# A change to a kernel

A Trainium2 kernel in raw Bass. Each change is traced through the code before it is run; then its result is given, and at the end why.

## The kernel

This version passes the check below. Lines that stand in the diff are not repeated here, as marked.

~~~python
from contextlib import ExitStack
import concourse.bass as bass
from concourse import mybir
F32 = mybir.dt.float32
F32R = mybir.dt.float32r
I32 = mybir.dt.int32
U8 = mybir.dt.uint8
ALU = mybir.AluOpType
ACT = mybir.ActivationFunctionType
P = 128
G = 4
HEADS = 8
EPS = 1e-5
# ... lines 14 to 22 stand in the diff
    eng.wait_ge(sem, value)
def hold_for(eng, sem, value, passed):
    if isinstance(value, int):
        return wait(eng, sem, value)
    eng.wait_ge(sem, value)
    eng.sem_inc(passed, 1)
def graph_layer(nc, x, adj, ln1_g, ln1_b, ln2_g, ln2_b, Wq, bq, Wk, bk, Wv, bv, Wo, bo, W1, b1, W2, b2, out):
    B, S, H = x.shape
    FF = W1.shape[1]
    NG = B // G
    D = H // HEADS
    KC = H // P
    FC = FF // P
    R = P // D
    TOK = G * P
    SCALE = float(D) ** -0.5
    assert S == P and D == 32 and TOK == BANK_COLS and KC == 2
    with ExitStack() as ctx:
        def sb(name, shape, dt=F32):
            return ctx.enter_context(nc.sbuf_tensor(name, shape, dt))
        def sem(name):
            return ctx.enter_context(nc.semaphore(name))
        ps = ctx.enter_context(nc.psum_tensor("ps", [P, 8, BANK_COLS], F32))
        w_hi = sb("w_hi", [P, 4, KC, H], F32R)
        w_lo = sb("w_lo", [P, 4, KC, H], F32R)
        w1_hi = sb("w1_hi", [P, KC, FF], F32R)
        w1_lo = sb("w1_lo", [P, KC, FF], F32R)
        w2_hi = sb("w2_hi", [P, FC, H], F32R)
        w2_lo = sb("w2_lo", [P, FC, H], F32R)
        stage_a = sb("stage_a", [P, 4, KC, H])
        stage_b = sb("stage_b", [P, KC, FF])
        stage_c = sb("stage_c", [P, FC, H])
        g1c, b1c, g2c, b2c = (sb(n, [P, KC]) for n in ("g1c", "b1c", "g2c", "b2c"))
        bqkv = sb("bqkv", [P, 3, KC])
        bff = sb("bff", [P, FC])
        qkv_bias = sb("qkv_bias", [P, 3, KC])
        ff_bias = sb("ff_bias", [P, FC])
        v_bias_wide = sb("v_bias_wide", [P, KC, P])
        bo_row = sb("bo_row", [P, H])
        b2_row = sb("b2_row", [P, H])
        o_bias_row = sb("o_bias_row", [P, H])
        ident = sb("ident", [P, P])
        x_in = sb("x_in", [P, G, H])
        adj_in = sb("adj_in", [P, G, S], U8)
        mask = sb("mask", [P, G, S])
        x_res = sb("x_res", [P, G, H])
        x_hat = sb("x_hat", [P, G, H])
        xT_hi = sb("xT_hi", [P, KC, TOK], F32R)
        xT_lo = sb("xT_lo", [P, KC, TOK], F32R)
# ... lines 72 to 84 stand in the diff
        x2 = sb("x2", [P, G, H])
        x2_res = sb("x2_res", [P, G, H])
        x2_hat = sb("x2_hat", [P, G, H])
        x2T_hi = sb("x2T_hi", [P, KC, TOK], F32R)
        x2T_lo = sb("x2T_lo", [P, KC, TOK], F32R)
        h_f32 = sb("h_f32", [P, 2, TOK])
        h_hi = sb("h_hi", [P, FC, TOK], F32R)
        h_lo = sb("h_lo", [P, FC, TOK], F32R)
        y_out = sb("y_out", [P, G, H])
        st = [sb(f"st{n}", [P, G, 6]) for n in (1, 2)]
# ... lines 95 to 103 stand in the diff
        ident_ready, bias_mm, bias_ready, wide_ready, orow_mm, orow_ready, w_ready, fold = (
            sem(n) for n in ("ident_ready", "bias_mm", "bias_ready", "wide_ready", "orow_mm", "orow_ready",
                             "w_ready", "fold"))
        pe_xT, pe_qk, pe_v, pe_score, pe_pT, pe_pv, pe_wo, pe_x2T, pe_w1, pe_w2 = (
            sem(n) for n in ("pe_xT", "pe_qk", "pe_v", "pe_score", "pe_pT", "pe_pv", "pe_wo", "pe_x2T",
                             "pe_w1", "pe_w2"))
        xT_hi_ok, qk_ok, exp_ok, x2T_hi_ok, h_f32_ok, h_hi_ok, pT_a_ok, oT_hi_ok = (
            sem(n) for n in ("xT_hi_ok", "qk_ok", "exp_ok", "x2T_hi_ok", "h_f32_ok", "h_hi_ok", "pT_a_ok",
                             "oT_hi_ok"))
        xT_lo_ok, v_ok, max_ok, neg_max_ok, inv_ok, x2T_lo_ok, h_lo_ok, pT_b_ok, oT_lo_ok, x2_ok, y_ok = (
            sem(n) for n in ("xT_lo_ok", "v_ok", "max_ok", "neg_max_ok", "inv_ok", "x2T_lo_ok", "h_lo_ok",
                             "pT_b_ok", "oT_lo_ok", "x2_ok", "y_ok"))
        stats_ok = [sem(f"stats{n}_ok") for n in (1, 2)]
        mv_ok = [sem(f"mv{n}_ok") for n in (1, 2)]
        rs_step = [sem(f"rs_step{n}") for n in (1, 2)]
        prob_n_ok, x_hat_ok, x_res_ok, x2_res_ok, x2_hat_ok, mask_ok = (
            sem(n) for n in ("prob_n_ok", "x_hat_ok", "x_res_ok", "x2_res_ok", "x2_hat_ok", "mask_ok"))
        pool_passed, dve_passed = sem("pool_passed"), sem("dve_passed")
        block = ctx.enter_context(nc.Block())
        @block.sync
        def _(sp):
            def load_group(i, first_graph):
                wait(sp, x_hat_ok, i * G)
                wait(sp, x_res_ok, i * G)
                wait(sp, mask_ok, i)
                sp.dma_start(x_in[:, :, :], x[bass.ds(first_graph, G)].rearrange("g p d -> p g d")).then_inc(x_loaded, 16)
                sp.dma_start(adj_in[:, :, :], adj[bass.ds(first_graph, G)].rearrange("g p d -> p g d")).then_inc(adj_loaded, 16)
            def store_group(m, first_graph):
                for j in range(G):
                    wait(sp, y_ok, 1 + m * G + (j + 1))
                    sp.dma_start(out[bass.ds(first_graph + j, 1)].rearrange("g p d -> p (g d)"),
                                 y_out[:, j, :]).then_inc(y_stored, 16)
            sp.sem_inc(y_stored, 1)
            sp.sem_inc(y_ok, 1)
            for n, w in enumerate((Wq, Wk, Wv, Wo)):
                sp.dma_start(stage_a[:, n, :, :], w.rearrange("(c p) n -> p c n", p=P)).then_inc(wa_in, 16)
            load_group(0, 0)
            sp.dma_start(stage_b[:, :, :], W1.rearrange("(c p) n -> p c n", p=P)).then_inc(wb_in, 16)
            sp.dma_start(stage_c[:, :, :], W2.rearrange("(c p) n -> p c n", p=P)).then_inc(wc_in, 16)
            load_group(1, G)
            with sp.Fori(1, NG - 1) as i:
                ahead = sp.snap(i * G + G)
                behind = [sp.snap(i * G - G + j) for j in range(G)]
                load_group(i + 1, ahead)
                for j in range(G):
                    sp.wait_ge(y_ok, 1 + i * G - G + (j + 1))
                    sp.dma_start(out[bass.ds(behind[j], 1)].rearrange("g p d -> p (g d)"),
                                 y_out[:, j, :]).then_inc(y_stored, 16)
            store_group(NG - 2, (NG - 2) * G)
            store_group(NG - 1, (NG - 1) * G)
            sp.wait_ge(y_stored, 1 + 16 * B)
        @block.tensor
        def _(pe):
            def split_mm(dst, pairs):
                passes = [p for sh, sl, mh, ml in pairs for p in ((sh, mh), (sh, ml), (sl, mh))]
                for n, (s, m) in enumerate(passes):
                    last = pe.matmul(dst, s, m, start=(n == 0), stop=(n == len(passes) - 1))
                return last
            def transpose_group(src, done):
                for c in range(KC):
# ... lines 164 to 170 stand in the diff
                wait(pe, xT_lo_ok, i * KC + KC)
                for n in range(2):
                    for c in range(KC):
                        cols = slice(c * P, (c + 1) * P)
# ... lines 175 to 183 stand in the diff
                              for k in range(KC)]).then_inc(pe_v, 1)
            def scores(i, j):
                if j == 0:
                    wait(pe, qk_ok, i * 4 + 4)
                rows = slice(j * P, (j + 1) * P)
                for c in range(KC):
                    for r in range(R):
                        part = slice(r * D, (r + 1) * D)
                        last = pe.matmul(ps[:, r, c * P:(c + 1) * P], qT[part, c, rows], kT[part, c, rows],
                                         start=True, stop=True)
                last.then_inc(pe_score, 1)
# ... lines 195 to 207 stand in the diff
                wait(pe, pT_b_ok, i * G + (j + 1))
                for c in range(KC):
                    for r in range(R):
                        h = c * R + r
                        last = pe.matmul(ps[r * D:(r + 1) * D, TA, c * P:(c + 1) * P], v_sb[:, j, h * D:(h + 1) * D],
                                         pT[:, h, :], start=True, stop=True)
                last.then_inc(pe_pv, 1)
            def project(i, j):
                wait(pe, oT_hi_ok, i * G + (j + 1))
                wait(pe, oT_lo_ok, i * G + (j + 1))
# ... lines 218 to 237 stand in the diff
                rows = slice(j * P, (j + 1) * P)
                passes = [p for f in range(FC) for p in ((h_hi[:, f, rows], w2_hi[:, f, :]),
                                                         (h_hi[:, f, rows], w2_lo[:, f, :]),
                                                         (h_lo[:, f, rows], w2_hi[:, f, :]))]
                first, end = {None: (0, 3 * FC), 0: (0, 3 * FC // 2), 1: (3 * FC // 2, 3 * FC)}[half]
                if first == 0:
                    wait(pe, h_hi_ok, m * FC + FC)
                    wait(pe, h_lo_ok, m * FC + FC)
                    wait(pe, y_ok, 1 + m * G + j)
                for n in range(first, end):
# ... lines 248 to 281 stand in the diff
                for c in range(KC):
                    for k in range(KC):
                        pe.matmul(ps[:, 0, n * KC + c:n * KC + c + 1], stage_a[:, n, k, c * P:(c + 1) * P],
                                  b1c[:, k:k + 1], start=(k == 0), stop=(k == KC - 1))
            pe.wait_ge(wb_in, 16)
            for f in range(FC):
                for k in range(KC):
                    last = pe.matmul(ps[:, 0, 8 + f:9 + f], stage_b[:, k, f * P:(f + 1) * P], b2c[:, k:k + 1],
                                     start=(k == 0), stop=(k == KC - 1))
            last.then_inc(bias_mm, 1)
            pe.wait_ge(wide_ready, 1)
            for k in range(KC):
                last = pe.matmul(ps[:, 1, 0:H], v_bias_wide[:, k, :], stage_a[:, 3, k, :], start=(k == 0), stop=(k == KC - 1))
# ... lines 295 to 306 stand in the diff
        def _(act):
            def copy_T(i, hi, mm_done, done):
                for c in range(KC):
                    wait(act, mm_done, i * KC + (c + 1))
                    act.copy(hi[:, c, :], ps[:, TA + c, :]).then_inc(done, 1)
            def q_k(i):
                for n, dst in enumerate((qT, kT)):
                    for c in range(KC):
                        wait(act, pe_qk, i * 4 + (n * KC + c + 1))
                        act.activation(dst[:, c, :], ps[:, n * KC + c, :], ACT.Identity, bias=qkv_bias[:, n, c:c + 1],
                                       scale=(SCALE, 1.0)[n]).then_inc(qk_ok, 1)
            def exps(i, j):
# ... lines 319 to 326 stand in the diff
                act.copy(pT[:, 0:R, :], ps[:, TA, :].rearrange("p (h q) -> p h q", h=R)).then_inc(pT_a_ok, 1)
            def attn_hi(i, j):
# ... lines 329 to 346 stand in the diff
                for j in range(G):
                    probs_T(i, j)
                    if j + 1 < G:
                        exps(i, j + 1)
                    attn_hi(i, j)
            for t, src in ((g1c[:, :], ln1_g), (b1c[:, :], ln1_b), (g2c[:, :], ln2_g), (b2c[:, :], ln2_b), (bqkv[:, 0, :], bq),
                           (bqkv[:, 1, :], bk), (bqkv[:, 2, :], bv), (bff[:, :], b1)):
                act.dma_start(t, src.rearrange("(c p) -> p c", p=P), allow_slow_non_contiguous=True).then_inc(vec_in, 16)
            act.dma_start(bo_row[:, :], bo.partition_broadcast(P)).then_inc(vec_in, 16)
            act.dma_start(b2_row[:, :], b2.partition_broadcast(P)).then_inc(vec_in, 16)
            act.wait_ge(bias_ready, 3)
# ... lines 358 to 363 stand in the diff
            def stats(ln, i, j, src):
# ... lines 365 to 390 stand in the diff
                    dve.tensor_tensor(lo[:, c, :], ps[:, TA + c, :], hi[:, c, :], ALU.subtract).then_inc(done, 1)
            def values(i):
                for j, bank in enumerate((WA, WB, TA, TB)):
                    wait(dve, pe_v, i * G + (j + 1))
                    dve.tensor_copy(v_sb[:, j, :], ps[:, bank, 0:H]).then_inc(v_ok, 1)
            def maxima(i, j):
                if j == 0:
                    wait(dve, mask_ok, i + 1)
                hold_for(dve, pe_score, i * G + (j + 1), dve_passed)
# ... lines 400 to 414 stand in the diff
            def attn_lo(i, j):
                wait(dve, oT_hi_ok, i * G + (j + 1))
                dve.tensor_tensor(oT_lo[:, :, :], ps[:, TA, 0:KC * P].rearrange("p (c q) -> p c q", c=KC),
                                  oT_hi[:, :, :], ALU.subtract).then_inc(oT_lo_ok, 1)
            def residual(i, j):
                wait(dve, pe_wo, i * G + (j + 1))
                if j == 0:
                    wait(dve, x_res_ok, i * G + G)
                    wait(dve, x2_hat_ok, i * G)
                    wait(dve, x2_res_ok, i * G)
# ... lines 425 to 435 stand in the diff
                wait(dve, y_stored, 1 + m * G * 16)
                dve.tensor_tensor(y_out[:, j, :], ps[:, WB, 0:H], x2_res[:, j, :], ALU.add).then_inc(y_ok, 1)
            def ln1_stats(i, j):
                if j == 0:
# ... lines 440 to 474 stand in the diff
                for k in range(KC):
                    dve.tensor_scalar(w_hi[:, n, k, :], stage_a[:, n, k, :], g1c[:, k:k + 1], None, ALU.mult).then_inc(fold, 1)
            dve.tensor_copy(w_hi[:, 3, :, :], stage_a[:, 3, :, :]).then_inc(fold, 1)
            dve.wait_ge(fold, 7)
            for n in range(3):
                for k in range(KC):
                    dve.scalar_tensor_tensor(out=w_lo[:, n, k, :], in0=stage_a[:, n, k, :], scalar=g1c[:, k:k + 1],
                                             in1=w_hi[:, n, k, :], op0=ALU.mult, op1=ALU.subtract).then_inc(w_ready, 1)
            dve.tensor_tensor(w_lo[:, 3, :, :], stage_a[:, 3, :, :], w_hi[:, 3, :, :], ALU.subtract).then_inc(w_ready, 1)
            dve.wait_ge(bias_mm, 1)
            dve.tensor_tensor(qkv_bias[:, :, :], ps[:, 0, 0:3 * KC].rearrange("p (n c) -> p n c", n=3), bqkv[:, :, :],
                              ALU.add).then_inc(bias_ready, 1)
            dve.tensor_tensor(ff_bias[:, :], ps[:, 0, 8:8 + FC], bff[:, :], ALU.add).then_inc(bias_ready, 1)
            dve.wait_ge(bias_ready, 2)
            dve.tensor_scalar(qkv_bias[:, 0, :], qkv_bias[:, 0, :], SCALE, None, ALU.mult).then_inc(bias_ready, 1)
            dve.tensor_copy(v_bias_wide[:, :, :], qkv_bias[:, 2, :].unsqueeze(2).broadcast_to([P, KC, P])).then_inc(wide_ready, 1)
            dve.wait_ge(orow_mm, 1)
            dve.tensor_tensor(o_bias_row[:, :], ps[:, 1, 0:H], bo_row[:, :], ALU.add).then_inc(orow_ready, 1)
            dve.wait_ge(wb_in, 16)
            for k in range(KC):
                dve.tensor_scalar(w1_hi[:, k, :], stage_b[:, k, :], g2c[:, k:k + 1], None, ALU.mult).then_inc(fold, 1)
            dve.wait_ge(wc_in, 16)
            for k in range(2):
                half = slice(k * FC // 2, (k + 1) * FC // 2)
                dve.tensor_copy(w2_hi[:, half, :], stage_c[:, half, :]).then_inc(fold, 1)
            dve.wait_ge(fold, 11)
            for k in range(KC):
                dve.scalar_tensor_tensor(out=w1_lo[:, k, :], in0=stage_b[:, k, :], scalar=g2c[:, k:k + 1],
                                         in1=w1_hi[:, k, :], op0=ALU.mult, op1=ALU.subtract).then_inc(w_ready, 1)
# ... lines 504 to 514 stand in the diff
        @block.gpsimd
        def _(pool):
            def hold(sem, value):
                hold_for(pool, sem, value, pool_passed)
            def make_mask(i):
                hold(adj_loaded, (i + 1) * 16)
                hold(max_ok, i * G * KC)
                nc.gpsimd.tensor_scalar(mask[:, :, :], adj_in[:, :, :], MASKED, -MASKED, ALU.mult, ALU.add).then_inc(mask_ok, 1)
            def apply_ln(ln, i, dst, src, done):
                hold(rs_step[ln], (i + 1) * RS_STEPS)
                for j in range(G):
                    nc.gpsimd.tensor_scalar(dst[:, j, :], src[:, j, :], neg_mu[ln][:, j:j + 1], rstd[ln][:, j:j + 1],
                                            ALU.add, ALU.mult).then_inc(done, 1)
            def ln1(i):
                hold(pe_xT, i * KC)
                apply_ln(0, i, x_hat, x_in, x_hat_ok)
            def add_o_bias(i, j):
# ... lines 532 to 557 stand in the diff
                hold(pe_x2T, i * KC)
                apply_ln(1, i, x2_hat, x2, x2_hat_ok)
            nc.gpsimd.memset(ident[:, :], 0.0).then_inc(ident_ready, 1)
            pool.wait_ge(ident_ready, 1)
            nc.gpsimd.affine_select(out=ident[:, :], in_=ident[:, :], compare_op=ALU.not_equal, fill=1.0, base=0,
                                    pattern=[[-1, P]], channel_multiplier=1).then_inc(ident_ready, 1)
            ln1(0)
            make_mask(0)
            pool.wait_ge(orow_ready, 1)
            for j in range(G):
                add_o_bias(0, j)
            body(0, True)
            with pool.Fori(1, NG - 1) as i:
                body(i, True)
            body(NG - 1, False)
_INS = ["x", "adj"] + ["L0_gnn_" + n for n in ("ln1_g", "ln1_b", "ln2_g", "ln2_b", "Wq", "bq", "Wk", "bk", "Wv", "bv",
                                               "Wo", "bo", "W1", "b1", "W2", "b2")]
def kernel(**inputs):
    import numpy as _np
    import concourse.bacc as _bacc
    from concourse import mybir as _mybir
    from concourse.bass_utils import run_bass_kernel_spmd as _run
    nc = _bacc.Bacc("TRN2", target_bir_lowering=False, num_devices=1)
    arrays, args = {}, []
    for name in _INS:
        a = _np.ascontiguousarray(inputs[name])
        arrays[f"in_{name}"] = a
        args.append(nc.dram_tensor(f"in_{name}", a.shape, _mybir.dt.from_np(a.dtype), kind="ExternalInput").ap())
    out = nc.dram_tensor("out_0", arrays["in_x"].shape, _mybir.dt.float32, kind="ExternalOutput").ap()
    graph_layer(nc, *args, out)
    r = _run(nc, [arrays], core_ids=[0])
    return r.results[0]["out_0"]
~~~

## The check

Each version is built for the chip and then run in the instruction-level simulator with its race detector on. The run must end, and the outputs must be finite and agree with the reference within bounds. A version can fail by a data race, a semaphore race, a deadlock, NaN or inf, wrong values, a read of memory that it has not written, or a refusal by the build. The simulator fills memory that was never written with NaN and refuses most reads of bytes that still belong to an earlier tile.

## Change 1, to the kernel above

~~~diff
--- before.py
+++ after.py
@@ -14,9 +14,11 @@
 MASKED = 1e30
 RSQRT_GUESS = 1597463007.0
 NEWTON = 3
+RS_PARTS = 1 + NEWTON
 RS_STEPS = 5 + 3 * NEWTON
 BANK_COLS = 512
 TA, TB, WA, WB = 4, 5, 6, 7
+UP_BANKS = (WA, WB, TA, TB)
 def wait(eng, sem, value):
     if isinstance(value, int) and value <= 0:
         return
@@ -72,13 +74,13 @@
         qT = sb("qT", [P, KC, TOK])
         kT = sb("kT", [P, KC, TOK])
         v_sb = sb("v_sb", [P, G, H])
-        masked = sb("masked", [P, HEADS, S])
-        row_max = sb("row_max", [P, HEADS])
-        neg_max = sb("neg_max", [P, HEADS])
-        prob = sb("prob", [P, HEADS, S])
-        row_sum = sb("row_sum", [P, HEADS])
-        inv_sum = sb("inv_sum", [P, HEADS])
-        prob_n = sb("prob_n", [P, HEADS, S])
+        masked = sb("masked", [P, 2, HEADS, S])
+        row_max = sb("row_max", [P, 2, HEADS])
+        neg_max = sb("neg_max", [P, 2, HEADS])
+        prob = sb("prob", [P, 2, HEADS, S])
+        row_sum = sb("row_sum", [P, 2, HEADS])
+        inv_sum = sb("inv_sum", [P, 2, HEADS])
+        prob_n = sb("prob_n", [P, 2, HEADS, S])
         pT = sb("pT", [P, HEADS, S])
         oT_hi = sb("oT_hi", [P, KC, P], F32R)
         oT_lo = sb("oT_lo", [P, KC, P], F32R)
@@ -95,9 +97,7 @@
         mv = [sb(f"mv{n}", [P, G, 2]) for n in (1, 2)]
         neg_mu = [sb(f"neg_mu{n}", [P, G]) for n in (1, 2)]
         rstd = [sb(f"rstd{n}", [P, G]) for n in (1, 2)]
-        var_eps = sb("var_eps", [P, G])
-        neg_half = sb("neg_half", [P, G])
-        nt = sb("nt", [P, G])
+        rs_tmp = [[sb(f"rs_{t}{n}", [P, G]) for t in ("var_eps", "neg_half", "a")] for n in (1, 2)]
         half_bits = sb("half_bits", [P, G], I32)
         wa_in, wb_in, wc_in, vec_in = (sem(n) for n in ("wa_in", "wb_in", "wc_in", "vec_in"))
         x_loaded, adj_loaded, y_stored = (sem(n) for n in ("x_loaded", "adj_loaded", "y_stored"))
@@ -164,7 +164,7 @@
                     for j in range(G):
                         last = pe.transpose(ps[:, TA + c, j * P:(j + 1) * P], src[:, j, c * P:(c + 1) * P], ident[:, :])
                     last.then_inc(done, 1)
-            def qkv(i):
+            def q_k(i):
                 wait(pe, x_hat_ok, i * G + G)
                 transpose_group(x_hat, pe_xT)
                 wait(pe, xT_hi_ok, i * KC + KC)
@@ -175,9 +175,13 @@
                         split_mm(ps[:, n * KC + c, :],
                                  [(w_hi[:, n, k, cols], w_lo[:, n, k, cols], xT_hi[:, k, :], xT_lo[:, k, :])
                                   for k in range(KC)]).then_inc(pe_qk, 1)
+            def values(i):
                 wait(pe, x2_ok, i * G)
                 wait(pe, y_ok, 1 + i * G - G)
                 for j, bank in enumerate((WA, WB, TA, TB)):
+                    if j == 2 and not isinstance(i, int):
+                        wait(pe, x2T_hi_ok, i * KC)
+                        wait(pe, x2T_lo_ok, i * KC)
                     rows = slice(j * P, (j + 1) * P)
                     split_mm(ps[:, bank, 0:H],
                              [(xT_hi[:, k, rows], xT_lo[:, k, rows], w_hi[:, 2, k, :], w_lo[:, 2, k, :])
@@ -195,13 +199,15 @@
             def transpose_probs(i, j):
                 if j == 0:
                     wait(pe, v_ok, i * G + G)
+                    if not isinstance(i, int):
+                        wait(pe, h_hi_ok, i * FC)
                 else:
                     wait(pe, oT_hi_ok, i * G + j)
                     wait(pe, oT_lo_ok, i * G + j)
                 for c in range(KC):
                     wait(pe, prob_n_ok, i * G * KC + (j * KC + c + 1))
                     for r in range(R):
-                        last = pe.transpose(ps[:, TA + c, r * P:(r + 1) * P], prob_n[:, c * R + r, :], ident[:, :])
+                        last = pe.transpose(ps[:, TA + c, r * P:(r + 1) * P], prob_n[:, j % 2, c * R + r, :], ident[:, :])
                     last.then_inc(pe_pT, 1)
             def attend(i, j):
                 wait(pe, pT_a_ok, i * G + (j + 1))
@@ -218,20 +224,18 @@
                 wait(pe, x2_ok, i * G + j)
                 split_mm(ps[:, WA, 0:H], [(oT_hi[:, k, :], oT_lo[:, k, :], w_hi[:, 3, k, :], w_lo[:, 3, k, :])
                                           for k in range(KC)]).then_inc(pe_wo, 1)
-            def mlp_up(m):
+            def mlp_transpose(m):
                 wait(pe, x2_hat_ok, m * G + G)
-                wait(pe, v_ok, m * G + 2 * G if not last_mlp[0] else NG * G)
                 transpose_group(x2_hat, pe_x2T)
+            def mlp_up(m, v_read):
                 wait(pe, x2T_hi_ok, m * KC + KC)
                 wait(pe, x2T_lo_ok, m * KC + KC)
-                if last_mlp[0]:
-                    wait(pe, x2_ok, NG * G)
-                    wait(pe, y_ok, 1 + (NG - 1) * G)
+                wait(pe, v_ok, v_read)
                 for f in range(FC):
                     cols = slice(f * P, (f + 1) * P)
-                    if f >= 2:
-                        wait(pe, h_hi_ok, m * FC + (f - 1))
-                    split_mm(ps[:, WA + f % 2, :],
+                    if f >= 4:
+                        wait(pe, h_hi_ok, m * FC + (f - 3))
+                    split_mm(ps[:, UP_BANKS[f % 4], :],
                              [(w1_hi[:, k, cols], w1_lo[:, k, cols], x2T_hi[:, k, :], x2T_lo[:, k, :])
                               for k in range(KC)]).then_inc(pe_w1, 1)
             def mlp_down(m, j, half=None):
@@ -248,34 +252,28 @@
                     last = pe.matmul(ps[:, WB, 0:H], *passes[n], start=(n == 0), stop=(n == 3 * FC - 1))
                 if end == 3 * FC:
                     last.then_inc(pe_w2, 1)
-            last_mlp = [False]
             def body(i, with_mlp):
                 m = i - 1
-                down = (lambda j, half=None: mlp_down(m, j, half)) if with_mlp else (lambda j, half=None: None)
-                qkv(i)
+                q_k(i)
+                if with_mlp:
+                    mlp_transpose(m)
+                values(i)
                 scores(i, 0)
                 if with_mlp:
-                    mlp_up(m)
-                transpose_probs(i, 0)
+                    mlp_up(m, i * G + G)
                 scores(i, 1)
-                attend(i, 0)
-                down(0)
-                transpose_probs(i, 1)
-                scores(i, 2)
-                project(i, 0)
-                attend(i, 1)
-                down(1)
-                transpose_probs(i, 2)
-                scores(i, 3)
-                project(i, 1)
-                attend(i, 2)
-                down(2)
-                transpose_probs(i, 3)
-                project(i, 2)
-                down(3, 0)
-                attend(i, 3)
-                down(3, 1)
-                project(i, 3)
+                for j in range(G):
+                    transpose_probs(i, j)
+                    if j >= 1:
+                        project(i, j - 1)
+                    if with_mlp:
+                        mlp_down(m, j, 0 if j == G - 1 else None)
+                    attend(i, j)
+                    if with_mlp and j == G - 1:
+                        mlp_down(m, j, 1)
+                    if j + 2 < G:
+                        scores(i, j + 2)
+                project(i, G - 1)
             pe.wait_ge(wa_in, 64)
             pe.wait_ge(vec_in, 16 * 10)
             for n in range(3):
@@ -295,12 +293,15 @@
             last.then_inc(orow_mm, 1)
             pe.wait_ge(ident_ready, 2)
             pe.wait_ge(orow_ready, 1)
-            pe.wait_ge(w_ready, 12)
+            pe.wait_ge(w_ready, 7)
             body(0, False)
+            pe.wait_ge(w_ready, 11)
             with pe.Fori(1, NG) as i:
                 body(i, True)
-            last_mlp[0] = True
-            mlp_up(NG - 1)
+            pe.wait_ge(x2_ok, NG * G)
+            pe.wait_ge(y_ok, 1 + (NG - 1) * G)
+            mlp_transpose(NG - 1)
+            mlp_up(NG - 1, NG * G)
             for j in range(G):
                 mlp_down(NG - 1, j)
         @block.scalar
@@ -319,8 +320,8 @@
                 for c in range(KC):
                     wait(act, neg_max_ok, i * G * KC + (j * KC + c + 1))
                     for h in range(c * R, (c + 1) * R):
-                        last = act.activation(prob[:, h, :], masked[:, h, :], ACT.Exp, bias=neg_max[:, h:h + 1],
-                                              accum_out=row_sum[:, h:h + 1])
+                        last = act.activation(prob[:, j % 2, h, :], masked[:, j % 2, h, :], ACT.Exp,
+                                              bias=neg_max[:, j % 2, h:h + 1], accum_out=row_sum[:, j % 2, h:h + 1])
                     last.then_inc(exp_ok, 1)
             def probs_T(i, j):
                 wait(act, pe_pT, i * G * KC + (j * KC + 1))
@@ -329,18 +330,19 @@
                 wait(act, pe_pv, i * G + (j + 1))
                 act.copy(oT_hi[:, :, :], ps[:, TA, 0:KC * P].rearrange("p (c q) -> p c q", c=KC)).then_inc(oT_hi_ok, 1)
             def gelus(m):
-                copy_T(m, x2T_hi, pe_x2T, x2T_hi_ok)
                 for f in range(FC):
                     wait(act, pe_w1, m * FC + (f + 1))
                     if f >= 2:
                         wait(act, h_lo_ok, m * FC + (f - 1))
-                    act.activation(h_f32[:, f % 2, :], ps[:, WA + f % 2, :], ACT.Gelu,
+                    act.activation(h_f32[:, f % 2, :], ps[:, UP_BANKS[f % 4], :], ACT.Gelu,
                                    bias=ff_bias[:, f:f + 1]).then_inc(h_f32_ok, 1)
-                    act.activation(h_hi[:, f, :], ps[:, WA + f % 2, :], ACT.Gelu,
+                    act.activation(h_hi[:, f, :], ps[:, UP_BANKS[f % 4], :], ACT.Gelu,
                                    bias=ff_bias[:, f:f + 1]).then_inc(h_hi_ok, 1)
             def body(i, with_mlp):
                 copy_T(i, xT_hi, pe_xT, xT_hi_ok)
                 q_k(i)
+                if with_mlp:
+                    copy_T(i - 1, x2T_hi, pe_x2T, x2T_hi_ok)
                 exps(i, 0)
                 if with_mlp:
                     gelus(i - 1)
@@ -358,6 +360,7 @@
             body(0, False)
             with act.Fori(1, NG) as i:
                 body(i, True)
+            copy_T(NG - 1, x2T_hi, pe_x2T, x2T_hi_ok)
             gelus(NG - 1)
         @block.vector
         def _(dve):
@@ -365,26 +368,26 @@
                 dve.bn_stats(st[ln][:, j, :], src[:, j, :]).then_inc(stats_ok[ln], 1)
                 hold_for(dve, stats_ok[ln], i * G + (j + 1), dve_passed)
                 dve.bn_aggr(mv[ln][:, j, :], st[ln][:, j, :]).then_inc(mv_ok[ln], 1)
-            def rsqrt_var(ln, i):
-                wait(dve, mv_ok[ln], i * G + G)
-                step = [0]
+            def rsqrt_var(ln, i, part):
+                step = [0 if part == 0 else 5 + 3 * (part - 1)]
                 def link(ins):
                     step[0] += 1
                     ins.then_inc(rs_step[ln], 1)
                     wait(dve, rs_step[ln], i * RS_STEPS + step[0])
-                y = rstd[ln]
-                dve.tensor_scalar(neg_mu[ln][:, :], mv[ln][:, :, 0], -1.0, None, ALU.mult).then_inc(rs_step[ln], 1)
-                step[0] += 1
-                link(dve.tensor_scalar(var_eps[:, :], mv[ln][:, :, 1], EPS, None, ALU.add))
-                link(dve.tensor_scalar(half_bits[:, :], var_eps[:, :].bitcast(I32), 1, None, ALU.logical_shift_right))
-                link(dve.tensor_scalar(y[:, :].bitcast(I32), half_bits[:, :], -1.0, RSQRT_GUESS, ALU.mult, ALU.add))
-                link(dve.tensor_scalar(neg_half[:, :], var_eps[:, :], -0.5, None, ALU.mult))
-                for _ in range(NEWTON):
-                    link(dve.tensor_tensor(nt[:, :], y[:, :], y[:, :], ALU.mult))
-                    link(dve.tensor_tensor(var_eps[:, :], nt[:, :], neg_half[:, :], ALU.mult))
-                    link(dve.scalar_tensor_tensor(out=y[:, :], in0=var_eps[:, :], scalar=1.5, in1=y[:, :],
+                y, (ve, nh, a) = rstd[ln], rs_tmp[ln]
+                if part == 0:
+                    wait(dve, mv_ok[ln], i * G + G)
+                    dve.tensor_scalar(neg_mu[ln][:, :], mv[ln][:, :, 0], -1.0, None, ALU.mult).then_inc(rs_step[ln], 1)
+                    step[0] += 1
+                    link(dve.tensor_scalar(ve[:, :], mv[ln][:, :, 1], EPS, None, ALU.add))
+                    link(dve.tensor_scalar(half_bits[:, :], ve[:, :].bitcast(I32), 1, None, ALU.logical_shift_right))
+                    link(dve.tensor_scalar(y[:, :].bitcast(I32), half_bits[:, :], -1.0, RSQRT_GUESS, ALU.mult, ALU.add))
+                    link(dve.tensor_scalar(nh[:, :], ve[:, :], -0.5, None, ALU.mult))
+                else:
+                    link(dve.tensor_tensor(a[:, :], y[:, :], y[:, :], ALU.mult))
+                    link(dve.tensor_tensor(a[:, :], a[:, :], nh[:, :], ALU.mult))
+                    link(dve.scalar_tensor_tensor(out=y[:, :], in0=a[:, :], scalar=1.5, in1=y[:, :],
                                                   op0=ALU.add, op1=ALU.mult))
-                assert step[0] == RS_STEPS
             def lo_T(i, lo, hi, hi_ok, done):
                 for c in range(KC):
                     wait(dve, hi_ok, i * KC + (c + 1))
@@ -400,15 +403,16 @@
                 for c in range(KC):
                     for r in range(R):
                         h = c * R + r
-                        last = dve.tensor_tensor_reduce(masked[:, h, :], ps[:, r, c * P:(c + 1) * P], mask[:, j, :],
-                                                        1.0, -3.0e38, ALU.add, ALU.max, row_max[:, h:h + 1])
+                        last = dve.tensor_tensor_reduce(masked[:, j % 2, h, :], ps[:, r, c * P:(c + 1) * P], mask[:, j, :],
+                                                        1.0, -3.0e38, ALU.add, ALU.max, row_max[:, j % 2, h:h + 1])
                     last.then_inc(max_ok, 1)
                     wait(dve, max_ok, i * G * KC + (j * KC + c + 1))
-                    dve.tensor_scalar(neg_max[:, c * R:(c + 1) * R], row_max[:, c * R:(c + 1) * R], -1.0, None,
+                    dve.tensor_scalar(neg_max[:, j % 2, c * R:(c + 1) * R], row_max[:, j % 2, c * R:(c + 1) * R], -1.0, None,
                                       ALU.mult).then_inc(neg_max_ok, 1)
-            def inverse(i, j):
-                wait(dve, exp_ok, i * G * KC + (j * KC + KC))
-                dve.reciprocal(inv_sum[:, :], row_sum[:, :]).then_inc(inv_ok, 1)
+            def inverse(i, j, c):
+                wait(dve, exp_ok, i * G * KC + (j * KC + c + 1))
+                hs = slice(c * R, (c + 1) * R)
+                dve.reciprocal(inv_sum[:, j % 2, hs], row_sum[:, j % 2, hs]).then_inc(inv_ok, 1)
             def probs_T(i, j):
                 wait(dve, pe_pT, i * G * KC + (j * KC + KC))
                 dve.tensor_copy(pT[:, R:2 * R, :], ps[:, TB, :].rearrange("p (h q) -> p h q", h=R)).then_inc(pT_b_ok, 1)
@@ -425,11 +429,11 @@
                 dve.tensor_tensor(x2[:, j, :], ps[:, WA, 0:H], x_res[:, j, :], ALU.add).then_inc(x2_ok, 1)
                 wait(dve, x2_ok, i * G + (j + 1))
                 stats(1, i, j, x2)
-            def gelu_lo(m):
-                lo_T(m, x2T_lo, x2T_hi, x2T_hi_ok, x2T_lo_ok)
+            def gelu_lo(m, meanwhile=lambda f: None):
                 for f in range(FC):
                     wait(dve, h_hi_ok, m * FC + (f + 1))
                     dve.tensor_tensor(h_lo[:, f, :], h_f32[:, f % 2, :], h_hi[:, f, :], ALU.subtract).then_inc(h_lo_ok, 1)
+                    meanwhile(f)
             def finish(m, j):
                 wait(dve, pe_w2, m * G + (j + 1))
                 wait(dve, x2_res_ok, m * G + (j + 1))
@@ -440,35 +444,49 @@
                     wait(dve, x_loaded, (i + 1) * 16)
                     wait(dve, x_hat_ok, i * G)
                 stats(0, i, j, x_in)
+            def next_ln1(i, f):
+                if f < G:
+                    ln1_stats(i + 1, f)
+                else:
+                    rsqrt_var(0, i + 1, f - G)
             def body(i, with_mlp, with_next):
                 m = i - 1
                 lo_T(i, xT_lo, xT_hi, xT_hi_ok, xT_lo_ok)
+                if with_mlp:
+                    for part in range(RS_PARTS):
+                        rsqrt_var(1, m, part)
+                    lo_T(m, x2T_lo, x2T_hi, x2T_hi_ok, x2T_lo_ok)
                 values(i)
                 maxima(i, 0)
-                inverse(i, 0)
+                for c in range(KC):
+                    inverse(i, 0, c)
+                meanwhile = (lambda f: next_ln1(i, f)) if with_next else (lambda f: None)
                 if with_mlp:
-                    gelu_lo(m)
+                    gelu_lo(m, meanwhile)
+                else:
+                    for f in range(FC):
+                        meanwhile(f)
+                maxima(i, 1)
                 for j in range(G):
                     probs_T(i, j)
-                    if j + 1 < G:
-                        maxima(i, j + 1)
-                    attn_lo(i, j)
-                    if j + 1 < G:
-                        inverse(i, j + 1)
                     if j >= 1:
                         residual(i, j - 1)
-                    if with_mlp:
+                    if j + 1 < G:
+                        inverse(i, j + 1, 0)
+                    if with_mlp and j < G - 1:
                         finish(m, j)
-                    if with_next and j < 2:
-                        ln1_stats(i + 1, 2 * j)
-                        ln1_stats(i + 1, 2 * j + 1)
-                    if with_next and j == 2:
-                        rsqrt_var(0, i + 1)
+                    if j + 1 < G:
+                        inverse(i, j + 1, 1)
+                    attn_lo(i, j)
+                    if with_mlp and j == G - 1:
+                        finish(m, j)
+                    if j + 2 < G:
+                        maxima(i, j + 2)
                 residual(i, G - 1)
-                rsqrt_var(1, i)
             for j in range(G):
                 ln1_stats(0, j)
-            rsqrt_var(0, 0)
+            for part in range(RS_PARTS):
+                rsqrt_var(0, 0, part)
             dve.wait_ge(wa_in, 64)
             dve.wait_ge(vec_in, 16 * 10)
             for n in range(3):
@@ -504,11 +522,13 @@
             for k in range(2):
                 half = slice(k * FC // 2, (k + 1) * FC // 2)
                 dve.tensor_tensor(w2_lo[:, half, :], stage_c[:, half, :], w2_hi[:, half, :], ALU.subtract).then_inc(w_ready, 1)
-            dve.engine_nop().then_inc(w_ready, 1)
             body(0, False, True)
             with dve.Fori(1, NG - 1) as i:
                 body(i, True, True)
             body(NG - 1, True, False)
+            for part in range(RS_PARTS):
+                rsqrt_var(1, NG - 1, part)
+            lo_T(NG - 1, x2T_lo, x2T_hi, x2T_hi_ok, x2T_lo_ok)
             gelu_lo(NG - 1)
             for j in range(G):
                 finish(NG - 1, j)
@@ -532,26 +552,28 @@
                 wait(pool, x2_ok, i * G + (j - G + 1))
                 nc.gpsimd.tensor_tensor(x_res[:, j, :], x_in[:, j, :], o_bias_row[:, :], ALU.add).then_inc(x_res_ok, 1)
             def normalise(i, j):
-                wait(pool, inv_ok, i * G + (j + 1))
-                for c in range(KC):
+                for c in range(KC):
+                    wait(pool, inv_ok, i * G * KC + (j * KC + c + 1))
                     hs = slice(c * R, (c + 1) * R)
-                    nc.gpsimd.tensor_tensor(prob_n[:, hs, :], prob[:, hs, :],
-                                            inv_sum[:, hs].unsqueeze(2).broadcast_to([P, R, S]), ALU.mult).then_inc(prob_n_ok, 1)
+                    nc.gpsimd.tensor_tensor(prob_n[:, j % 2, hs, :], prob[:, j % 2, hs, :],
+                                            inv_sum[:, j % 2, hs].unsqueeze(2).broadcast_to([P, R, S]), ALU.mult).then_inc(prob_n_ok, 1)
             def add_b2(i, j):
                 wait(pool, x2_ok, i * G + (j + 1))
                 wait(pool, y_ok, 1 + i * G + (j - G + 1))
                 nc.gpsimd.tensor_tensor(x2_res[:, j, :], x2[:, j, :], b2_row[:, :], ALU.add).then_inc(x2_res_ok, 1)
             def body(i, with_next):
-                for j in range(G):
-                    normalise(i, j)
-                    if j >= 2:
-                        add_b2(i, j - 2)
-                        if with_next:
-                            add_o_bias(i + 1, j - 2)
+                normalise(i, 0)
+                normalise(i, 1)
                 if with_next:
                     ln1(i + 1)
+                normalise(i, 2)
+                add_b2(i, 0)
+                if with_next:
+                    add_o_bias(i + 1, 0)
+                normalise(i, 3)
+                if with_next:
                     make_mask(i + 1)
-                for j in (G - 2, G - 1):
+                for j in range(1, G):
                     add_b2(i, j)
                     if with_next:
                         add_o_bias(i + 1, j)
~~~

### Trace

1. Hunks in order.
   - Constants: `RS_PARTS`=4, `UP_BANKS`=(6,7,4,5).
   - SBUF: `masked`, `prob`, `prob_n`, `row_max`, `neg_max`, `row_sum`, `inv_sum` gain a dimension of 2; the rsqrt temporaries except `half_bits` become one set per layer norm.
   - PE: `qkv` splits into `q_k` and `values`, with new waits on `x2T_hi_ok`, `x2T_lo_ok` and `h_hi_ok`; `prob_n` is indexed by `j % 2`.
   - PE: `mlp_up` splits off `mlp_transpose` and rotates four banks; `body` is reordered; `w_ready` is awaited at 7, then 11.
   - ACT: `exps` uses slot `j % 2`, `gelus` uses `UP_BANKS`, and `copy_T` of x2T moves earlier.
   - DVE: rsqrt comes in parts, `inverse` goes per c, `gelu_lo` carries LN1 work, `maxima(i, 1)` is hoisted, and the nop is dropped.
   - Pool: `normalise` waits per c, and the body is reordered.

2. Space. KC=2, H=256. `next_ln1` runs the four rsqrt parts at f=4..7, so FC=8 suits it; FF itself is not printed. With FC=8 the weights and stages take 72 KiB and h_hi/h_lo take 32. The three doubled big tiles take 24, and the remaining activations and rows about 73. That makes roughly 201 KiB plus under 1 KiB of small tiles, against about 208 usable. It fits.

3. Weights counter. `w_lo` gives 6+1=7, `w1_lo` adds 2 and `w2_lo` adds 2, making 11. DVE waits `fold` 7 and 11 before those, so value 7 covers w_hi/w_lo and 11 covers the MLP weights. Removing `engine_nop` goes with 12 becoming 11. The counts agree.

4. Inverse counter. DVE increments `inv_ok` once per (j, c), so 8 per group. Pool waits `i * G * KC + (j * KC + c + 1)`: for i=0, j=0 this is 1, 2; for j=3 it is 7, 8; for i=1 it starts at 9. This matches. Pool's half reads `row_sum` reciprocals after the right exponentials, since `exp_ok` is waited with the same index.

5. Banks TA/TB. In trip i=1, PE transposes x_hat into 4 and 5, then waits `xT_hi_ok` and `xT_lo_ok` at 4, which closes the reads. `mlp_transpose(0)` then writes 4 and 5. `values(1)` at j=2 writes bank 4 after `x2T_hi_ok` 2 and `x2T_lo_ok` 2, the values reached once m=0 is read. `mlp_up` waits `v_ok` i*G+G=8 before banks 6, 7, 4, 5. At f=4 it waits `h_hi_ok` m*FC+1, so the Gelu reads of bank 6 are over. `transpose_probs(1, 0)` waits `h_hi_ok` 8 = i*FC, so the last Gelu reads are past. Closed.

6. Banks 0 to 3. `scores` writes `ps[:, r, c * P:(c + 1) * P]` for r=0..3, for every j, into the same columns 0:256. Its only wait is `if j == 0: wait(pe, qk_ok, i * 4 + 4)`. DVE `maxima(i, j)` reads those columns after `pe_score` i*4+j+1. Is the read of j finished before the write of j+1? The old body put `transpose_probs(i, 0)` between `scores(i, 0)` and `scores(i, 1)`. Its `prob_n_ok` wait follows from inverse, exp, neg_max and max, so it carried the order. That call now sits after `scores(i, 1)`.

7. Trip i≥1. Between the two scores stands `mlp_up(m, i * G + G)`. Its wait at f=4 on `h_hi_ok` m*FC+1 is met by ACT `gelus`, issued after `exps(i, 0)`. ScalarE is strict FIFO by the Trainium skill's page on TensorE, and `exps(i, 0)` waits for both `neg_max_ok` increments. Those come from DVE after `max_ok` for each c. So `maxima(i, 0)` has read banks 0–3 before `scores(i, 1)`. Closed by `wait(pe, h_hi_ok, m * FC + (f - 3))`.

8. Trip i=0, called as `body(0, False)`. With `with_mlp` false, `mlp_transpose` and `mlp_up` are skipped. The PE sequence is `q_k(0)`, `values(0)`, `scores(0, 0)`, `scores(0, 1)`. `scores(0, 1)` has j=1, so it takes no wait at all. PE issues its first matmul into bank 0, columns 0:128, straight after the last matmul of `scores(0, 0)`. Meanwhile DVE, released by `pe_score`≥1, starts `tensor_tensor_reduce` on bank 0, columns 0:128, then on banks 1–3, eight reads in all. No increment by DVE is awaited by PE in between: the previous PE waits are `qk_ok` 4 and those in `values`, both preceding the read. Could the read be ordered before the write indirectly? `v_ok`, `prob_n_ok` and `pT_b_ok` are awaited only in `transpose_probs(0, 0)` and `attend(0, 0)`, after `scores(0, 1)`. Nothing orders the pair. The Trainium skill's PSUM page says engine accesses to one bank and quadrant at once collide and are not arbitrated by hardware.

9. Later scores. `scores(i, 2)` follows `attend(i, 0)`, which waits `pT_b_ok` i*4+1. DVE issues that copy after `maxima(i, 1)`, and VectorE is strict FIFO, so the read is over. `scores(i, 3)` follows `attend(i, 1)`; its DVE copy `probs_T(i, 1)` follows `maxima(i, 2)` at the end of pass j=0. `q_k(i+1)` over banks 0–3 follows `transpose_probs(i, 3)`, which waited for the last prob_n. All closed, leaving only the i=0 pair.

10. Slots. `maxima(i, 2)` overwrites masked slot 0 after `probs_T(i, 0)`, whose `pe_pT` wait implies prob_n of j=0, hence its exps. `exps(i, 2)` comes after ACT's `probs_T(i, 1)`, by which time Pool has read prob slot 0 for j=0. Closed.

11. Liveness. Pool's `ln1(i + 1)` holds on `rs_step[0]`, which DVE completes within the FC loop before `maxima(i, 1)`. For i=0 the `else` loop calls `meanwhile(f)` eight times with FC=8. Pool's `normalise(i, 1)` needs DVE work of pass j=0, which needs only `normalise(i, 0)`. No circular wait is found.

12. Weighing. The unordered access in step 8 is present on every schedule, in the first group. The DVE read must start after `scores(0, 0)`, exactly when PE is free to overwrite. Overwritten scores would also give wrong values for graph 0, but the race is met first. The forecast is a data race on PSUM banks 0–3 between `scores(0, 1)` and `maxima(0, 0)`.

Verdict before the run: it fails with a data race (chance of passing: 4 in 100).

### Result

The version failed with a data race.

~~~text
PsumBankConflict: PSUM bank conflict (core 0): DVE READ(ps) and the earlier PE WRITE(ps) both use PSUM bank 0, partitions 0-31, and nothing orders them: the earlier instruction is PE instruction #99 and engine DVE is only synchronized with PE instructions through #94.
Prior Instruction I-255 :  PE Matmult out=[dt.float32@ps_set+128:[[4096, 128], [1, 128]]] in=[dt.float32@kT_set+640:[[1024, 32], [1, 128]], dt.float32@qT_set+640:[[1024, 32], [1, 128]]] start_tensor_calc=True stop_tensor_calc=True tile_size=(32, 128) tile_position=(0, 0) 
Current Instruction I-1412 : DVE TENSOR_TENSOR_REDUCE_ADD_MAX wait:S[pe_score]>=1 out=[dt.float32@masked_set:[[2048, 128], [1, 128]], dt.float32@row_max_set:[[16, 128], [1, 1]]] in=[dt.float32@ps_set:[[4096, 128], [1, 128]], dt.float32@mask_set:[[512, 128], [1, 128]], -300000000000000000000000000000000000000, 1] isa_opcode=174 verify=True op_name=TENSOR_TENSOR_REDUCE_ADD_MAX rd1_en=True subdim=0 shape=CustomDveShape.TTSS imm2=0.0 row=1 perf_max=0 stateful=False 
  Fil
~~~

## Trying a fix

Step 8 found it: the DVE read is `maxima(0, 0)`, released by `pe_score`>=1, and PE #99, reading `qT`/`kT` at +640 (c=1, j=1), belongs to `scores(0, 1)`. PE must await `max_ok`, which counts those reads.

~~~diff
--- before.py
+++ after.py
@@ -190,4 +190,6 @@
                 if j == 0:
                     wait(pe, qk_ok, i * 4 + 4)
+                else:
+                    wait(pe, max_ok, i * G * KC + j * KC)
                 rows = slice(j * P, (j + 1) * P)
                 for c in range(KC):
~~~

`maxima` adds KC=2 to `max_ok` per graph, so `scores(0, 1)` waits for 2, after all eight reads. No circular wait appears: `maxima(i, j - 1)` needs only work issued before `scores(i, j)`. Later `max_ok` increments follow counted ones on DVE, which also waits for each, so no semaphore race is expected. Space is unchanged. The chief remaining risk is a second fault, hidden by the first, in the reordered bodies or left-out lines. Chance of passing: 88 in 100.

The patched version passed the check.

The passing run shows the race gone and no second fault in the check; the patched version was not run on a chip. The patch cures the fault: PE now waits for the reads it would overwrite. It gives up the overlap of `scores(0, 1)` with `maxima(0, 0)`, which was the fault itself. The wait is redundant where `h_hi_ok` or `pT_b_ok` already gives order. Trip 0 alone could instead keep the old call order; that was not run. The risk named in left-out lines was empty for the kernel, because every line marked there stands in the diff.

## Why change 1 failed

The deciding rule is in the message, and the Trainium skill's PSUM page supports it: a PE write and a VectorE read in one bank and quadrant must be ordered. Before the change, the `prob_n_ok` waits of `transpose_probs(i, 0)` gave that order.

On a chip, overlap raises `PSUM_COLLISION` and corrupts data, and the next graph's scores may replace unread ones (not run).

The trace in hindsight. Step 8 decided it, and step 7 rightly excluded i≥1 by the `h_hi_ok` wait. In step 8, "those in `values`" is false for trip 0: the bounds on `x2_ok` and `y_ok` are at most 0 there, so `wait` returns at once, and the two `x2T` waits are skipped for an int `i`. The pair stays unordered either way.

Step 11 is false in "which needs only `normalise(i, 0)`". `inverse(i, 1, c)` also needs `exp_ok` from `exps(i, 1)`, and for i≥1 `finish(m, 0)`, which stands before `inverse(i, 1, 1)`, also waits for `pe_w2`, `x2_res_ok` and `y_stored`.

Step 2's FC=8 was inferred, since FF is not printed. The build went through, so its space estimate was no obstacle. The patched version's pass in the simulator supports steps 10 and 11 on slots and on the absence of a deadlock. It does not test step 7 on `scores(i, 1)` for i≥1, nor step 9 on `scores(i, 2)` and `scores(i, 3)`, because the added wait covers every j≥1; there the printed code alone carries the argument. The overwritten scores named in step 12 share this cause, and the added wait removes them in the patched version.

To carry over. When a producer call is moved ahead of a call whose waits also protected a reused PSUM bank, look for another wait that covers the previous reader. Check this separately in the first trip, where a conditional stage such as `mlp_up` is skipped.
